# A change to a kernel

A Trainium2 kernel in Tile. Each change is traced through the code before it is run; then its result is given, and at the end why.

## The inputs

From the reference program:

~~~python
kernel_name = 'mk_conv_seq_d2_conv_nchw512_f4ee38'
~~~

The reference program's inputs, by name, type and shape:

~~~text
x: float32 [8, 512, 32, 32]
L0_conv_gn_weight: float32 [512]
L0_conv_gn_bias: float32 [512]
L0_conv_w_qkv: float32 [1536, 512]
L0_conv_b_qkv: float32 [1536]
L0_conv_w_proj: float32 [512, 512]
L0_conv_b_proj: float32 [512]
L1_conv_gamma: float32 [512]
L1_conv_beta: float32 [512]
L1_conv_q_w: float32 [512, 512]
L1_conv_q_b: float32 [512]
L1_conv_k_w: float32 [512, 512]
L1_conv_k_b: float32 [512]
L1_conv_v_w: float32 [512, 512]
L1_conv_v_b: float32 [512]
L1_conv_p_w: float32 [512, 512]
L1_conv_p_b: float32 [512]
~~~

## The kernel

This version passes the check below. Parts that the changes do not touch are left out, as marked.

~~~python
from contextlib import ExitStack
import concourse.bass as bass
import concourse.tile as tile
from concourse import mybir
from concourse.bass import ds, ts
from concourse.masks import make_identity
from concourse._compat import with_exitstack
F32 = mybir.dt.float32
I32 = mybir.dt.int32
AF = mybir.ActivationFunctionType
ALU = mybir.AluOpType
# ... lines 12 to 18 stand in the diff
def two_attention_blocks_kernel(
    ctx: ExitStack,
    tc: tile.TileContext,
    x: bass.AP,
    w: bass.AP,
    params: bass.AP,
    gmat: bass.AP,
    out: bass.AP,
):
    nc = tc.nc
    B, C, T = x.shape
    KC = C // P
    HT = T // 2
    NS = T // P
    const = ctx.enter_context(tc.tile_pool(name="const", bufs=1))
    small = ctx.enter_context(tc.tile_pool(name="small", bufs=3))
    par = const.tile([P, 4 * len(PARAMS)], F32, name="par")
    nc.scalar.dma_start(par, params)
    gm = const.tile([P, 2, P], F32, name="gm")
    nc.scalar.dma_start(gm, gmat.rearrange("l p m -> p l m"))
    ident = const.tile([P, P], F32, name="ident")
    make_identity(nc, ident)
    ones = const.tile([P, P], F32, name="ones")
    nc.vector.memset(ones, 1.0)
# ... lines 43 to 48 left out
    def matmul(*args, **kw):
        tc.keep_in_program_order(nc.tensor.matmul(*args, **kw))
    def transpose(*args):
        tc.keep_in_program_order(nc.tensor.transpose(*args))
    def pcols(name):
        i = 4 * PARAMS.index(name)
        return par[:, i : i + 4]
    def pcol(name, c):
        return pcols(name)[:, c : c + 1]
    ubias = const.tile([P, KC], F32, name="ubias")
    obias = [const.tile([P, KC], F32, name=f"obias{i}") for i in range(2)]
    dram = ctx.enter_context(tc.tile_pool(name="dram", bufs=1, space=bass.MemoryType.DRAM))
    products = {n: dram.tile([C, C], F32, name=f"product_{n}") for n in "mz"}
    weights = {"q": w[0], "k": w[1], "v": w[2], "p": w[3], **products}
    class GroupNorm:
        def __init__(self, layer, uid):
            self.layer, self.uid = layer, uid
            self.mv = small.tile([P, KC, 2], F32, tag="mv", name=f"mv_{uid}")
            self.st = [None] * KC
        def half_stats(self, c, half, xh):
            if self.st[c] is None:
                self.st[c] = small.tile([P, 2, 6], F32, tag="bnst", bufs=4, name=f"bnst_{self.uid}_{c}")
            nc.vector.bn_stats(self.st[c][:, half, :], xh)
        def end_stats(self, c):
            nc.vector.bn_aggr(self.mv[:, c, :], self.st[c])
        def stats(self, c, xt):
            for i in range(2):
                self.half_stats(c, i, xt[:, ts(i, HT)])
# ... lines 77 to 83 stand in the diff
            nc.vector.tensor_sub(d, mean, self.gmean)
            d2 = small.tile([P, KC], F32, tag="d2", name=f"d2_{self.uid}")
            nc.vector.tensor_mul(d2, d, d)
# ... lines 87 to 93 stand in the diff
            nc.gpsimd.tensor_tensor(rstd, ve, mhalf, ALU.pow)
            self.s = small.tile([P, KC], F32, tag="s", name=f"s_{self.uid}")
            nc.vector.tensor_mul(self.s, rstd, pcols(f"gn_w{self.layer}"))
            ms = small.tile([P, KC], F32, tag="ms", name=f"ms_{self.uid}")
            nc.vector.tensor_mul(ms, self.gmean, self.s)
            self.b = small.tile([P, KC], F32, tag="b", name=f"b_{self.uid}")
            nc.vector.tensor_sub(self.b, pcols(f"gn_b{self.layer}"), ms)
        def apply(self, engine, dst, src, c):
            s, b = self.s[:, c : c + 1], self.b[:, c : c + 1]
            if engine is nc.scalar:
                nc.scalar.activation(dst, src, AF.Identity, bias=b, scale=s)
            else:
                engine.tensor_scalar(dst, src, s, b, ALU.mult, ALU.add)
    def left_sums(lo, hi, s124, add, sub):
        n = len(lo)
        s1, s2, s4 = ([f(j) for j in range(n)] for f in s124)
        a11, a21, a12, a22 = [l[0] for l in lo], [l[1] for l in lo], [h[0] for h in hi], [h[1] for h in hi]
        steps = [lambda j=j: add(s1[j], a21[j], a22[j]) for j in range(n)]
        steps += [lambda j=j: sub(s2[j], s1[j], a11[j]) for j in range(n)]
        steps += [lambda j=j: sub(a21[j], a11[j], a21[j]) for j in range(n)]
        steps += [lambda j=j: sub(s4[j], a12[j], s2[j]) for j in range(n)]
        return {1: a11, 2: a12, 3: s4, 4: a22, 5: s1, 6: s2, 7: a21}, steps
    def right_sums(lo, hi, t124, sub):
# ... lines 117 to 128 stand in the diff
        wpool = ctx.enter_context(tc.tile_pool(name="wpool", bufs=3))
        upool = ctx.enter_context(tc.tile_pool(name="upool", bufs=1))
        rpool = ctx.enter_context(tc.tile_pool(name="rpool", bufs=2))
        rowpool = ctx.enter_context(tc.tile_pool(name="rows", bufs=3, space=bass.MemoryType.DRAM))
        spool = ctx.enter_context(tc.tile_pool(name="spill", bufs=2, space=bass.MemoryType.DRAM))
        ps_sc = ctx.enter_context(tc.tile_pool(name="ps_sc", bufs=3, space=bass.MemoryType.PSUM))
        ps_acc = ctx.enter_context(tc.tile_pool(name="ps_acc", bufs=2, space=bass.MemoryType.PSUM))
        def big_tile(name, shape=(P, T)):
            return big.tile(list(shape), F32, tag="big", name=name)
        def pair_tile(name):
            return big_tile(name, (P, 2, HT))
        def acc_tile(name):
            return ps_acc.tile([P, HT], F32, tag="acc", name=name)
        def sc_tile(name):
            return ps_sc.tile([P, 2, HT], F32, tag="sc", name=name)
        def load_x(b, c, what):
            t = big_tile(f"{what}_{b}_{c}")
            nc.sync.dma_start(t, x[b, c * P : (c + 1) * P, :])
            return t
        background = []
# ... lines 149 to 169 stand in the diff
                    elif p == 2:
                        done(i, 0, 0, ps["a"][:, i, :], None)
                    elif p == 6:
                        upper(u2, i, "u")
                    elif p == 7:
                        upper(u3, i, "w")
                        done(i, 1, 1, ps["c"][:, i, :], u3[i])
                    elif p == 4:
# ... lines 178 to 188 stand in the diff
        def prepare(n):
            t = wpool.tile([P, 7, 2, C // 2], F32, tag="w", name=f"prepare_{n}")
            half = lambda kh, mh: weights[n][ts(kh, C // 2), ts(mh, C // 2)].rearrange("(k p) m -> p k m", p=P)
            f = weight_factors(t)
            for p, kh, mh in ((1, 0, 0), (7, 0, 1), (4, 1, 1), (2, 1, 0)):
                nc.sync.dma_start(f[p], half(kh, mh))
            _, steps = left_sums(
                [(f[1], f[7])], [(f[2], f[4])], (lambda j: f[5], lambda j: f[6], lambda j: f[3]),
                nc.vector.tensor_add, nc.vector.tensor_sub,
            )
            return t, steps
# ... lines 200 to 205 left out
        def load_weight():
            if uses:
                n = uses.pop(0)
                t = wpool.tile([P, 7, 2, C // 2], F32, tag="w", name=f"w_{n}_{len(uses)}")
                nc.sync.dma_start(t, wdram[n])
                loaded.append((n, t))
        def weight(n):
            name, t = loaded.pop(0)
            assert name == n
            return weight_factors(t)
        def image_factors(h, uid):
            tiles = [pair_tile(f"t{i}_{uid}") for i in (1, 2, 4)]
            halves = lambda t: (t[:, :HT], t[:, HT:])
            return right_sums(
                [halves(t) for t in h[:2]], [halves(t) for t in h[2:]],
                [lambda j, t=t: t[:, j, :] for t in tiles], nc.vector.tensor_sub,
            )
# ... lines 223 to 236 stand in the diff
            def done(i, r, c, ps, u):
                dst = out[2 * c + i][:, :, ts(r, C // 2)]
                src = ps.rearrange("p (a b) -> p a b", a=2)
                if u is None:
                    nc.scalar.copy(dst, src)
                else:
                    nc.vector.tensor_add(dst, src, u.rearrange("p (a b) -> p a b", a=2))
            wino(name, mm, done, **kw)
            return out
        def biased(out, bias):
            def done(i, r, c, ps, u):
                oc = 2 * r + i
                dst = out[oc][:, ts(c, HT)]
                if u is None:
                    nc.scalar.activation(dst, ps, AF.Identity, bias=bias[:, oc : oc + 1])
                else:
                    nc.vector.scalar_tensor_tensor(dst, ps, bias[:, oc : oc + 1], u, ALU.add, ALU.add)
            return done
        def channel_tiles(name):
            return [big_tile(f"{name}_{c}") for c in range(KC)]
        def conv(wf, hf, bias, name, **kw):
            out = channel_tiles(name)
# ... lines 259 to 270 stand in the diff
            nc.gpsimd.tensor_tensor(all_recs, all_recs, rc, ALU.add)
            rows = rowpool.tile([2, 4, P], F32, tag="rows", name=f"rows_{uid}")
            nc.sync.dma_start(rows.rearrange("j i n -> i j n"), rc[0:P:32, :, :])
            if across:
                r = pair_tile(f"r_{uid}")
                for j in range(2):
                    row = rows[j : j + 1].rearrange("j i n -> j (i n)")
                    nc.sync.dma_start(r[:, j, :], row.to_broadcast([P, HT]))
            else:
                r = rpool.tile([P, HT], F32, tag="r", name=f"r_{uid}")
                for j in range(2):
                    row = rows[j : j + 1].rearrange("j i n -> j (i n)")
                    nc.sync.dma_start(r[ts(j, 64), :], row.to_broadcast([64, HT]))
# ... lines 284 to 336 stand in the diff
            flat = total.rearrange("p a b -> p (a b)")
            scale = C**-0.5
            tiles = {}
            halves = lambda t: (t[:, :HT], t[:, HT:])
            ef = {p: [] for p in range(1, 8)}
# ... lines 342 to 348 stand in the diff
                    s = 4 * c + 2 * j + i
                    dst = e[s][:, ts(r, HT)]
                    if u is None:
                        nc.scalar.activation(dst, ps, AF.Exp, scale=scale)
                    else:
                        nc.vector.tensor_add(dst, ps, u)
                        nc.scalar.activation(dst, dst, AF.Exp, scale=scale)
                    if (r, c) == (1, 0):
                        if s == 0:
                            background.append(lambda: nc.gpsimd.tensor_copy(flat, e[0]))
                        else:
                            background.append(lambda: nc.vector.tensor_add(flat, flat, e[s]))
                    elif (r, c) == (0, 1):
                        background.append(lambda: nc.vector.tensor_add(flat, flat, e[s]))
                        if i == 1:
                            t = [pair_tile(f"t{n}_{uid}_{j}") for n in (1, 2, 4)]
                            fs, steps = right_sums(
                                [halves(e[2 * j + n]) for n in range(2)], [halves(e[4 + 2 * j + n]) for n in range(2)],
                                [lambda n, t=t: t[:, n, :] for t in t], nc.vector.tensor_sub,
                            )
# ... lines 369 to 380 stand in the diff
                oc = 2 * row + i
                o = upool.tile([P, HT], F32, tag="o", bufs=2, name=f"o_{uid}_{oc}_{c}")
                if u is None:
                    nc.vector.tensor_mul(o, ps, r[:, c, :])
                else:
                    nc.vector.tensor_add(o, ps, u)
                    nc.vector.tensor_mul(o, o, r[:, c, :])
# ... lines 388 to 394 stand in the diff
                nc.sync.dma_start(ts_[h], w[i, ts(h, C // 2), :].rearrange("(kc p) o -> p kc o", p=P))
            return [ts_[kc // 2][:, kc % 2, :] for kc in range(KC)]
        def natural(wt, nm):
            ts_ = [pair_tile(f"nat{nm}_{h}") for h in range(2)]
            t = [ts_[o // 2][:, o % 2, :] for o in range(KC)]
# ... lines 400 to 406 stand in the diff
                    nc.scalar.copy(t[o], pt)
            return t
        def product(lhs, rhs, nm):
            ts_ = [pair_tile(f"prod{nm}_{h}") for h in range(2)]
# ... lines 411 to 417 stand in the diff
        def bias_product(dst, lhs, vec, add, nm):
# ... lines 419 to 425 stand in the diff
                    nc.vector.tensor_copy(dst[:, oc : oc + 1], ps[:, 0:1])
                else:
                    nc.vector.tensor_add(dst[:, oc : oc + 1], ps[:, 0:1], pcol(add, oc))
        def prologue():
            raw_k = raw("k", 5)
            raw_q = raw("q", 4)
            h0 = [load_x(0, c, "h0") for c in range(KC)]
            first = {n: prepare(n) for n in "vqk"}
            wk = natural(raw_k, "k")
            wq = natural(raw_q, "q")
# ... lines 436 to 441 stand in the diff
            norm.affine(acc_tile("gvar_0_0")[:, :KC])
            for c in range(KC):
                norm.apply(nc.scalar if c % 2 else nc.gpsimd, h0[c], h0[c], c)
# ... lines 445 to 456 stand in the diff
            x1 = [load_x(1, c, "x1") for c in range(KC)] if B > 1 else []
            norm1 = GroupNorm(0, "0_1")
# ... lines 459 to 464 stand in the diff
            bias_product(obias[1], raw_p, "bv1", "bp1", "o")
            bias_product(obias[0], raw("p0", 3), "bv0", "bp0", "o0")
            later = []
            for n in "pmz":
                t, steps = prepare(n)
                later.append(steps)
                later.append([lambda n=n, t=t: keep(n, t), load_weight])
            return v, q, k, norm1, later
        v, q, k, norm0, later = prologue()
        for b in range(B):
            more = b + 1 < B
            extra = [[] for _ in range(2 * 2 * KC)]
            for i, fs in enumerate(later):
                extra[i] += fs
            later = []
            if more:
                h0 = [load_x(b + 1, c, "h0") for c in range(KC)]
                hf0, steps = image_factors(h0, f"h0_{b + 1}")
                for c in range(KC):
# ... lines 484 to 502 stand in the diff
                run_background(len(background))
            norm1 = GroupNorm(1, f"1_{b}")
            def residual(i, r, c, ps, u):
                oc = 2 * r + i
                xh = xt[oc][:, ts(c, HT)]
                nc.vector.scalar_tensor_tensor(xh, ps, obias[0][:, oc : oc + 1], xh, ALU.add, ALU.add)
                if u is not None:
                    nc.vector.tensor_add(xh, xh, u)
# ... lines 511 to 519 stand in the diff
            affine = lambda: norm1.affine(acc_tile(f"gvar_1_{b}")[:, :KC])
            def normed():
# ... lines 522 to 549 stand in the diff
                for c in range(KC):
                    def ahead(c=c, b=b):
                        norm0.stats(c, load_x(b + 2, c, "ahead"))
                    background.append(ahead)
# ... lines 554 to 571 stand in the diff
            if more:
                q, k, v = ([None] * KC for _ in range(3))
                def fetch(i, c):
                    t = (pair_tile if i == 2 else big_tile)(f"{'qkv'[i]}0_{b + 1}_{c}_again")
                    nc.sync.dma_start(t.rearrange("p a b -> p (a b)") if i == 2 else t, spill[i, c])
# ... lines 577 to 584 stand in the diff
        ):
            extreme = small.tile([P, 1], F32, tag="extreme", name=f"extreme{i}")
            nc.vector.tensor_reduce(extreme, t, AX.XY, op)
            nc.vector.tensor_scalar(good[:, i : i + 1], extreme, limit, None, within)
# ... lines 589 to 595 stand in the diff
        qkpool = ctx.enter_context(tc.tile_pool(name="gqka", bufs=1))
        work = ctx.enter_context(tc.tile_pool(name="gwork", bufs=2))
        ps_sc = ctx.enter_context(tc.tile_pool(name="gps_sc", bufs=2, space=bass.MemoryType.PSUM))
        ps_acc = ctx.enter_context(tc.tile_pool(name="gps_acc", bufs=2, space=bass.MemoryType.PSUM))
        wpool = ctx.enter_context(tc.tile_pool(name="gw", bufs=2))
        def weight(n):
            t = wpool.tile([P, KC, C], F32, tag="w", name=f"g_w_{n}")
            nc.sync.dma_start(t, weights[n].rearrange("(kc p) o -> p kc o", p=P))
            return t
        def acc_tile(name):
            return ps_acc.tile([P, HT], F32, tag="acc", name=name)
        def normed(layer, xt):
            norm = GroupNorm(layer, f"general_{layer}")
            for c in range(KC):
                norm.stats(c, xt[c])
            norm.group_mean(acc_tile(f"g_gmean_{layer}")[:, :KC])
            norm.affine(acc_tile(f"g_gvar_{layer}")[:, :KC])
            h = [imgs.tile([P, T], F32, tag=f"h{c}", name=f"g_h{layer}_{c}") for c in range(KC)]
# ... lines 614 to 616 left out
        def by_channel(wt, h, biases, name):
            t = [qkpool.tile([P, T], F32, tag=f"{name}{oc}", name=f"g_{name}_{oc}") for oc in range(KC)]
            for oc in range(KC):
                for th in range(2):
                    ps = acc_tile(f"g_ps_{name}_{oc}_{th}")
                    for kc in range(KC):
                        nc.tensor.matmul(
                            ps, wt[:, kc, ts(oc, P)], h[kc][:, ts(th, HT)], start=(kc == 0), stop=(kc == KC - 1)
                        )
                    nc.vector.tensor_scalar(t[oc][:, ts(th, HT)], ps, biases[:, oc : oc + 1], None, ALU.add)
            return t
        def by_token(wt, h, name):
            t = qkpool.tile([P, NS, C], F32, tag="v", name=f"g_{name}")
            for s in range(NS):
                ps = acc_tile(f"g_ps_{name}_{s}")
                for kc in range(KC):
                    nc.tensor.matmul(ps, h[kc][:, ts(s, P)], wt[:, kc, :], start=(kc == 0), stop=(kc == KC - 1))
                nc.vector.tensor_copy(t[:, s, :], ps)
            return t
        def softmax_transposed(score, scale, uid):
            sc = ps_sc.tile([P, T], F32, tag="sc", name=f"g_sc_{uid}")
            for sh in range(2):
                score(sc[:, ts(sh, HT)], sh)
            top = work.tile([P, 1], F32, tag="top", name=f"g_top_{uid}")
            nc.vector.tensor_reduce(top, sc, AX.X, ALU.max)
            ntop = work.tile([P, 1], F32, tag="ntop", name=f"g_ntop_{uid}")
            nc.vector.tensor_scalar(ntop, top, -scale, None, ALU.mult)
            e = work.tile([P, T], F32, tag="e", name=f"g_e_{uid}")
            rsum = work.tile([P, 1], F32, tag="rsum", name=f"g_rsum_{uid}")
            nc.scalar.activation(e, sc, AF.Exp, bias=ntop, scale=scale, accum_out=rsum)
# ... lines 647 to 649 left out
            eT = work.tile([P, NS, P], F32, tag="eT", name=f"g_eT_{uid}")
            for g in range(NS // 4):
                pt = acc_tile(f"g_tr_{uid}_{g}")
                for j in range(4):
                    nc.tensor.transpose(pt[:, ts(j, P)], e[:, ts(4 * g + j, P)], ident)
                nc.vector.tensor_copy(eT[:, ts(g, 4), :], pt.rearrange("p (a b) -> p a b", a=4))
# ... lines 656 to 659 left out
        h = normed(0, xt)
        q = by_channel(weight("q"), h, pcols("bq0"), "q")
        k = by_channel(weight("k"), h, pcols("bk0"), "k")
        v = by_token(weight("v"), h, "v0")
        a = [qkpool.tile([P, T], F32, tag=f"a{c}", name=f"g_a_{c}") for c in range(KC)]
        for hp in range(KC):
            for t in range(NS):
                ps = acc_tile(f"g_av0_{hp}_{t}")
                for j in range(2):
                    rows = slice(j * 64, (j + 1) * 64)
                    def score(dst, sh, rows=rows):
                        nc.tensor.matmul(dst, q[hp][rows, ts(t, P)], k[hp][rows, ts(sh, HT)], start=True, stop=True)
                    eT = softmax_transposed(score, (C // 8) ** -0.5, f"0_{hp}_{t}_{j}")
                    for s in range(NS):
                        nc.tensor.matmul(
                            ps[rows, :P], v[:, s, hp * P + j * 64 : hp * P + (j + 1) * 64], eT[:, s, :],
                            start=(s == 0), stop=(s == NS - 1),
                        )
                nc.vector.tensor_copy(a[hp][:, ts(t, P)], ps[:, :P])
        wp = weight("p")
        for oc in range(KC):
            for th in range(2):
                ps = acc_tile(f"g_ps_p_{oc}_{th}")
                for kc in range(KC):
                    nc.tensor.matmul(
                        ps, wp[:, kc, ts(oc, P)], a[kc][:, ts(th, HT)], start=(kc == 0), stop=(kc == KC - 1)
                    )
                xh = xt[oc][:, ts(th, HT)]
                nc.vector.scalar_tensor_tensor(xh, ps, obias[0][:, oc : oc + 1], xh, ALU.add, ALU.add)
        h = normed(1, xt)
        g = by_channel(weight("m"), h, ubias, "q")
        z = by_token(weight("z"), h, "z1")
        for t in range(NS):
            def score(dst, sh):
                for kc in range(KC):
                    nc.tensor.matmul(
                        dst, g[kc][:, ts(t, P)], h[kc][:, ts(sh, HT)], start=(kc == 0), stop=(kc == KC - 1)
                    )
            eT = softmax_transposed(score, C**-0.5, f"1_{t}")
            for c in range(KC):
                ps = acc_tile(f"g_av1_{t}_{c}")
                for s in range(NS):
                    nc.tensor.matmul(
                        ps[:, :P], z[:, s, ts(c, P)], eT[:, s, :], start=(s == 0), stop=(s == NS - 1)
                    )
                xq = xt[c][:, ts(t, P)]
                nc.vector.scalar_tensor_tensor(xq, ps[:, :P], obias[1][:, c : c + 1], xq, ALU.add, ALU.add)
# ... lines 707 to 715 left out
def kernel(**inputs):
# ... lines 717 to 720 left out
    B, C, H, W = x.shape
    NH, KC = 8, C // P
    w0 = np.asarray(inputs["L0_conv_w_qkv"]).reshape(NH, 3, C // NH, C).transpose(1, 3, 0, 2).reshape(3, C, C)
    b0 = np.asarray(inputs["L0_conv_b_qkv"]).reshape(NH, 3, C // NH).transpose(1, 0, 2).reshape(3, C)
# ... lines 725 to 733 left out
    for i, n in enumerate((C // 32, C // 8)):
        for g in range(P // n):
            gmat[i, g * n : (g + 1) * n, g * n : (g + 1) * n] = 1.0 / n
    arrays = {
        "in_x": np.ascontiguousarray(x.reshape(B, C, H * W)),
# ... lines 739 to 743 left out
    args = [nc.dram_tensor(n, a.shape, mybir.dt.from_np(a.dtype), kind="ExternalInput").ap() for n, a in arrays.items()]
    args.append(nc.dram_tensor("out", (B, C, H * W), F32, kind="ExternalOutput").ap())
# ... lines 746 to 748 left out
    return np.asarray(r.results[0]["out"]).reshape(B, C, H, W)
~~~

## The check

Each version is built for the chip and then run in the instruction-level simulator with its race detector on. The run must end, and the outputs must be finite and agree with the reference within bounds. A version can fail by a data race, a semaphore race, a deadlock, NaN or inf, wrong values, a read of memory that it has not written, or a refusal by the build. The simulator fills memory that was never written with NaN and refuses most reads of bytes that still belong to an earlier tile. Tile gives a tile its slot at its first write; tiles of one tag take their slots in the order in which the code first writes them, while other ready work may be reordered; a deadlock over slots is found when the kernel is built.

## Change 1, to the kernel above

~~~diff
--- before.py
+++ after.py
@@ -12,7 +12,7 @@
 AX = mybir.AxisListType
 P = 128
 EPS = 1e-5
-NBIG = 33
+NBIG = 32
 RECIPROCALS_MIN, RECIPROCALS_MAX = 1e-20, 1e20
 PARAMS = ["gn_w0", "gn_b0", "bq0", "bk0", "bv0", "bp0", "gn_w1", "gn_b1", "bq1", "bk1", "bv1", "bp1"]
 @with_exitstack
@@ -77,7 +77,7 @@
             self.end_stats(c)
         def group_mean(self, ps):
             mean, var = self.mv[:, :, 0], self.mv[:, :, 1]
-            nc.tensor.matmul(ps, gm[:, self.layer, :], mean, start=True, stop=True)
+            matmul(ps, gm[:, self.layer, :], mean, start=True, stop=True)
             self.gmean = small.tile([P, KC], F32, tag="gmean", name=f"gmean_{self.uid}")
             nc.vector.tensor_copy(self.gmean, ps)
             d = small.tile([P, KC], F32, tag="d", name=f"d_{self.uid}")
@@ -87,7 +87,7 @@
             self.dv = small.tile([P, KC], F32, tag="dv", name=f"dv_{self.uid}")
             nc.vector.tensor_add(self.dv, d2, var)
         def affine(self, ps):
-            nc.tensor.matmul(ps, gm[:, self.layer, :], self.dv, start=True, stop=True)
+            matmul(ps, gm[:, self.layer, :], self.dv, start=True, stop=True)
             ve = small.tile([P, KC], F32, tag="ve", name=f"ve_{self.uid}")
             nc.vector.tensor_scalar(ve, ps, EPS, None, ALU.add)
             rstd = small.tile([P, KC], F32, tag="rstd", name=f"rstd_{self.uid}")
@@ -117,12 +117,10 @@
         n = len(lo)
         t1, t2, t4 = ([f(j) for j in range(n)] for f in t124)
         b11, b12, b21, b22 = [l[0] for l in lo], [l[1] for l in lo], [h[0] for h in hi], [h[1] for h in hi]
-        steps = []
-        for j in range(n):
-            steps.append(lambda j=j: sub(t1[j], b12[j], b11[j]))
-            steps.append(lambda j=j: sub(t2[j], b22[j], t1[j]))
-            steps.append(lambda j=j: sub(b12[j], b22[j], b12[j]))
-            steps.append(lambda j=j: sub(t4[j], b21[j], t2[j]))
+        steps = [lambda j=j: sub(t1[j], b12[j], b11[j]) for j in range(n)]
+        steps += [lambda j=j: sub(t2[j], b22[j], t1[j]) for j in range(n)]
+        steps += [lambda j=j: sub(b12[j], b22[j], b12[j]) for j in range(n)]
+        steps += [lambda j=j: sub(t4[j], b21[j], t2[j]) for j in range(n)]
         return {1: b11, 2: b21, 3: b22, 4: t4, 5: t1, 6: t2, 7: b12}, steps
     def main_path(ctx):
         big = ctx.enter_context(tc.tile_pool(name="big", bufs=NBIG))
@@ -149,21 +147,25 @@
         def run_background(n):
             for _ in range(min(n, len(background))):
                 background.pop(0)()
-        def wino(uid, mm, done, order=(1, 2, 6, 5, 7, 4, 3), hooks=(), back=2):
+        tail = []
+        def finish():
+            while tail:
+                tail.pop(0)()
+        def wino(uid, mm, done, middle=(6, 2, 5, 7), hooks=(), after=(), back=2):
             hooks = list(hooks)
             ps, t1, u2, u3 = {}, {}, {}, {}
             bank = {1: "a", 2: "a", 6: "b", 7: "b", 4: "b", 5: "c", 3: "c"}
-            ran = set()
             def u_tile(what, i):
-                return upool.tile([P, HT], F32, tag=f"{what}{i}", name=f"{what}{i}_{uid}")
+                return upool.tile([P, HT], F32, tag=f"{what}{i}", bufs=2 if what == "t" else 1, name=f"{what}{i}_{uid}")
             def upper(t, i, what):
                 t[i] = u_tile(what, i)
                 nc.vector.tensor_add(t[i], ps["b"][:, i, :], t1[i])
-            for p in order:
-                if bank[p] not in ps:
+            def step(p):
+                start = bank[p] not in ps
+                if start:
                     ps[bank[p]] = sc_tile(f"ps{bank[p]}_{uid}")
                 for i in range(2):
-                    mm(p, i, ps[bank[p]][:, i, :], bank[p] not in ran)
+                    mm(p, i, ps[bank[p]][:, i, :], start)
                     if p == 1:
                         t1[i] = u_tile("t", i)
                         nc.scalar.copy(t1[i], ps["a"][:, i, :])
@@ -178,11 +180,14 @@
                         done(i, 1, 0, ps["b"][:, i, :], t1[i])
                     elif p == 3:
                         done(i, 0, 1, ps["c"][:, i, :], u2[i])
-                ran.add(bank[p])
                 run_background(back)
-                if hooks:
-                    for f in hooks.pop(0):
-                        f()
+                for f in hooks.pop(0) if hooks else ():
+                    f()
+            step(1)
+            finish()
+            for p in middle:
+                step(p)
+            tail.extend([lambda: step(4), lambda: step(3), *after])
         wdram = {n: dram.tile([P, 7, 2, C // 2], F32, name=f"sums_{n}") for n in weights}
         def weight_factors(t):
             return {p: t[:, p - 1, :, :] for p in range(1, 8)}
@@ -223,14 +228,14 @@
         def by_channel(wf, hf, uid, done, **kw):
             def mm(p, i, ps, start):
                 for k in range(2):
-                    nc.tensor.matmul(ps, wf[p][:, k, ts(i, P)], hf[p][k], start=start and k == 0, stop=k == 1, skip_group_check=True)
+                    matmul(ps, wf[p][:, k, ts(i, P)], hf[p][k], start=start and k == 0, stop=k == 1, skip_group_check=True)
             wino(uid, mm, done, **kw)
         def by_token(wf, hf, name, **kw):
             out = [big_tile(f"{name}_{j}", (P, 2, C)) for j in range(NS // 2)]
             def mm(p, i, ps, start):
                 for jj in range(2):
                     for k in range(2):
-                        nc.tensor.matmul(
+                        matmul(
                             ps[:, ts(jj, C // 2)], hf[p][k][:, ts(2 * i + jj, P)], wf[p][:, k, :],
                             start=start and (jj, k) == (0, 0), stop=(jj, k) == (1, 1), skip_group_check=True,
                         )
@@ -259,12 +264,9 @@
             by_channel(wf, hf, name, biased(out, bias), **kw)
             return out
         def reciprocals(total, uid, across):
-            if across:
-                sums = acc_tile(f"sums_{uid}")[:, : 2 * P].rearrange("p (a b) -> p a b", a=2)
-            else:
-                sums = sc_tile(f"sums_{uid}")[:, 0, : 2 * P].rearrange("p (a b) -> p a b", a=2)
+            sums = acc_tile(f"sums_{uid}")[:, : 2 * P].rearrange("p (a b) -> p a b", a=2)
             for i in range(4):
-                nc.tensor.matmul(sums[ts(i, 32), :, :], ones[:, :32], total[:, :, ts(i, P)], start=True, stop=True)
+                matmul(sums[ts(i, 32), :, :], ones[:, :32], total[:, :, ts(i, P)], start=True, stop=True)
             rc = rpool.tile([P, 2, P], F32, tag="rc", name=f"rc_{uid}")
             nc.vector.reciprocal(rc, sums)
             nc.vector.tensor_tensor(low_recs, low_recs, rc, ALU.min)
@@ -284,53 +286,44 @@
             return r
         def attention0(b, q, k, v, extra):
             a = channel_tiles(f"a0_{b}")
-            ending = []
-            NB = 4
+            scaled = None
             for hp in range(KC):
                 for tb in range(2):
                     uid = f"0_{b}_{hp}_{tb}"
                     total = pair_tile(f"sum_{uid}")
+                    es = []
+                    for s in range(NS):
+                        sc = sc_tile(f"sc_{uid}_{s}")
+                        for j in range(2):
+                            matmul(
+                                sc[:, j, :], k[hp][ts(j, 64), ts(s, P)], q[hp][ts(j, 64), ts(tb, HT)],
+                                start=True, stop=True,
+                            )
+                        e = pair_tile(f"e_{uid}_{s}")
+                        nc.scalar.activation(e, sc, AF.Exp, scale=(C // 8) ** -0.5)
+                        if s == 1:
+                            nc.vector.tensor_add(total, es[0], e)
+                        elif s > 1:
+                            nc.vector.tensor_add(total, total, e)
+                        es.append(e)
+                    for f in extra.pop(0) if extra else ():
+                        f()
+                    if scaled:
+                        scaled()
                     av = acc_tile(f"av_{uid}")
-                    prev = None
-                    for part in range(NS // NB):
-                        es = []
-                        for s in range(part * NB, (part + 1) * NB):
-                            sc = sc_tile(f"sc_{uid}_{s}")
-                            for j in range(2):
-                                nc.tensor.matmul(
-                                    sc[:, j, :],
-                                    k[hp][j * 64 : (j + 1) * 64, ts(s, P)],
-                                    q[hp][j * 64 : (j + 1) * 64, ts(tb, HT)],
-                                    start=True, stop=True,
-                                )
-                            e = pair_tile(f"e_{uid}_{s}")
-                            nc.scalar.activation(e, sc, AF.Exp, scale=(C // 8) ** -0.5)
-                            if s == 1:
-                                nc.vector.tensor_add(total, prev, e)
-                            elif s > 1:
-                                nc.vector.tensor_add(total, total, e)
-                            prev = e
-                            es.append(e)
-                        if ending:
-                            ending.pop(0)()
-                        for f in extra.pop(0) if extra else ():
-                            f()
-                        for s in range(part * NB, (part + 1) * NB):
-                            for j in range(2):
-                                nc.tensor.matmul(
-                                    av[j * 64 : (j + 1) * 64, :],
-                                    v[s // 2][:, s % 2, hp * P + j * 64 : hp * P + (j + 1) * 64],
-                                    es[s - part * NB][:, j, :],
-                                    start=(s == 0), stop=(s == NS - 1),
-                                )
-                    r = {}
-                    def sums(uid=uid, total=total, r=r):
-                        r[0] = reciprocals(total, uid, False)
+                    for s in range(NS):
+                        for j in range(2):
+                            matmul(
+                                av[ts(j, 64), :], v[s // 2][:, s % 2, hp * P + j * 64 : hp * P + (j + 1) * 64],
+                                es[s][:, j, :], start=(s == 0), stop=(s == NS - 1),
+                            )
+                    for f in extra.pop(0) if extra else ():
+                        f()
+                    r = reciprocals(total, uid, False)
                     def scaled(hp=hp, tb=tb, av=av, r=r):
-                        nc.vector.tensor_mul(a[hp][:, ts(tb, HT)], av, r[0])
-                    ending += [sums, scaled]
+                        nc.vector.tensor_mul(a[hp][:, ts(tb, HT)], av, r)
             assert not extra
-            return a, ending
+            return a, scaled
         def scores1(b, gf, hf, uid):
             e = [big_tile(f"e_{uid}_{s}") for s in range(NS)]
             total = pair_tile(f"sum_{uid}")
@@ -342,7 +335,7 @@
             for j in range(2):
                 def mm(p, i, ps, start):
                     for k in range(2):
-                        nc.tensor.matmul(
+                        matmul(
                             ps, hf[p][k][:, ts(2 * j + i, P)], gf[p][k], start=start and k == 0, stop=k == 1, skip_group_check=True
                         )
                 def done(i, r, c, ps, u):
@@ -369,12 +362,12 @@
                             for p in fs:
                                 ef[p] += fs[p]
                             background.extend(steps)
-                wino(f"sc_{uid}_{j}", mm, done)
+                wino(f"sc_{uid}_{j}", mm, done, middle=(6, 2, 5, 7) if j else (2, 5, 6, 7))
             return e, total, ef
         def values1(b, zf, ef, r, xt, uid, hooks):
             def mm(p, i, ps, start):
                 for k in range(4):
-                    nc.tensor.matmul(
+                    matmul(
                         ps, zf[p][k // 2][:, k % 2, ts(i, P)], ef[p][k], start=start and k == 0, stop=k == 3, skip_group_check=True
                     )
             def done(i, row, c, ps, u):
@@ -388,7 +381,7 @@
                 xh = xt[oc][:, ts(c, HT)]
                 nc.vector.scalar_tensor_tensor(xh, o, obias[1][:, oc : oc + 1], xh, ALU.add, ALU.add)
                 nc.sync.dma_start(out[b, oc * P : (oc + 1) * P, ts(c, HT)], xh)
-            wino(f"av_{uid}", mm, done, hooks=hooks)
+            wino(f"av_{uid}", mm, done, middle=(2, 5, 6, 7), hooks=hooks, back=4)
         def raw(n, i):
             ts_ = [pair_tile(f"raw{n}_{h}") for h in range(2)]
             for h in range(2):
@@ -400,7 +393,7 @@
             for o in range(KC):
                 pt = acc_tile(f"tr_w{nm}_{o}")
                 for kc in range(KC):
-                    nc.tensor.transpose(pt[:, ts(kc, P)], wt[kc][:, ts(o, P)], ident)
+                    transpose(pt[:, ts(kc, P)], wt[kc][:, ts(o, P)], ident)
                 if o % 2 == 0:
                     nc.vector.tensor_copy(t[o], pt)
                 else:
@@ -411,7 +404,7 @@
             for ic in range(KC):
                 ps = acc_tile(f"ps_w{nm}_{ic}")
                 for kc in range(KC):
-                    nc.tensor.matmul(ps, lhs[kc][:, ts(ic, P)], rhs[kc], start=(kc == 0), stop=(kc == KC - 1))
+                    matmul(ps, lhs[kc][:, ts(ic, P)], rhs[kc], start=(kc == 0), stop=(kc == KC - 1))
                 nc.scalar.copy(ts_[ic // 2][:, ic % 2, :], ps)
             for h in range(2):
                 nc.sync.dma_start(products[nm][ts(h, C // 2), :].rearrange("(kc p) o -> p kc o", p=P), ts_[h])
@@ -419,7 +412,7 @@
             for oc in range(KC):
                 ps = acc_tile(f"ps_b{nm}_{oc}")
                 for kc in range(KC):
-                    nc.tensor.matmul(
+                    matmul(
                         ps[:, 0:1], lhs[kc][:, ts(oc, P)], pcol(vec, kc), start=(kc == 0), stop=(kc == KC - 1)
                     )
                 if add is None:
@@ -436,6 +429,8 @@
             norm = GroupNorm(0, "0_0")
             for c in range(KC):
                 norm.stats(c, h0[c])
+            for f in first["v"][1]:
+                f()
             product(wq, wk, "m")
             norm.group_mean(acc_tile("gmean_0_0")[:, :KC])
             bias_product(ubias, wk, "bq1", None, "u")
@@ -445,12 +440,11 @@
             raw_v = raw("v", 6)
             raw_p = raw("p", 7)
             hf, steps = image_factors(h0, "h0_0")
-            for n in "vqk":
-                background.extend(first[n][1][:2])
-                if n == "v":
-                    background.extend(steps)
-                background.extend(first[n][1][2:])
-            v = by_token(weight_factors(first["v"][0]), hf, "v0_0", back=6)
+            background.extend(steps)
+            for n in "qk":
+                background.extend(first[n][1])
+            v = by_token(weight_factors(first["v"][0]), hf, "v0_0", middle=(2, 5, 6, 7), back=4)
+            finish()
             run_background(len(background))
             for n in "vqk":
                 keep(n, first[n][0])
@@ -459,6 +453,7 @@
             background.extend(lambda c=c: norm1.stats(c, x1[c]) for c in range(len(x1)))
             q = conv(weight_factors(first["q"][0]), hf, pcols("bq0"), "q0_0")
             k = conv(weight_factors(first["k"][0]), hf, pcols("bk0"), "k0_0")
+            finish()
             norm1.group_mean(acc_tile("gmean_0_1")[:, :KC])
             product(natural(raw_v, "v"), raw_p, "z")
             norm1.affine(acc_tile("gvar_0_1")[:, :KC])
@@ -484,19 +479,19 @@
                     extra[2 + c].append(lambda c=c: norm0.apply(nc.scalar, h0[c], h0[c], c))
                 for i, f in enumerate(steps):
                     extra[8 + i].append(f)
-            a, ending = attention0(b, q, k, v, extra)
+            a, scaled = attention0(b, q, k, v, extra)
             xt = [load_x(b, c, "x") for c in range(KC)]
             af, steps = image_factors(a, f"a_{b}")
-            ends = [[ending[0]], [ending[1], lambda: background.extend(steps)]]
+            ends = [[], [scaled, lambda: background.extend(steps)]]
             spill = None
             if more:
                 spill = spool.tile([3, KC, P, T], F32, tag="spill", name=f"spill_{b}")
                 def store(i, tiles):
                     for c in range(KC):
                         nc.sync.dma_start(spill[i, c], tiles[c].rearrange("p a b -> p (a b)") if i == 2 else tiles[c])
-                vn = by_token(weight("v"), hf0, f"v0_{b + 1}", hooks=ends)
-                load_weight()
-                store(2, vn)
+                vn = by_token(
+                    weight("v"), hf0, f"v0_{b + 1}", hooks=ends, after=[load_weight, lambda: store(2, vn)]
+                )
             else:
                 for f in sum(ends, []):
                     f()
@@ -511,9 +506,7 @@
                 background.append(lambda: norm1.half_stats(oc, c, xh))
                 if c == 1 - r:
                     background.append(lambda: norm1.end_stats(oc))
-            by_channel(weight("p"), af, f"p_{b}", residual)
-            load_weight()
-            run_background(len(background))
+            by_channel(weight("p"), af, f"p_{b}", residual, after=[load_weight])
             h1 = channel_tiles(f"h1_{b}")
             hf1, steps1 = image_factors(h1, f"h1_{b}")
             mean = lambda: norm1.group_mean(acc_tile(f"gmean_1_{b}")[:, :KC])
@@ -522,28 +515,33 @@
                 for c in range(KC):
                     norm1.apply((nc.scalar, nc.gpsimd)[c % 2] if more else (nc.scalar, nc.vector)[c % 2], h1[c], xt[c], c)
             if more:
-                qn = conv(weight("q"), hf0, pcols("bq0"), f"q0_{b + 1}", hooks=[[mean], [], [affine], [normed]])
-                load_weight()
-                store(0, qn)
-                background.extend(steps1)
-                kn = conv(weight("k"), hf0, pcols("bk0"), f"k0_{b + 1}")
-                load_weight()
-                store(1, kn)
+                all_background = lambda: run_background(len(background))
+                hooks = [[], [all_background], [mean], [affine], [normed, lambda: background.extend(steps1)]]
+                qn = conv(
+                    weight("q"), hf0, pcols("bq0"), f"q0_{b + 1}", hooks=hooks,
+                    after=[load_weight, lambda: store(0, qn)],
+                )
+                kn = conv(
+                    weight("k"), hf0, pcols("bk0"), f"k0_{b + 1}", after=[load_weight, lambda: store(1, kn)]
+                )
+                run_background(len(background))
             else:
+                finish()
+                run_background(len(background))
                 mean()
                 affine()
                 normed()
                 background.extend(steps1)
-            run_background(len(background))
-            g = conv(weight("m"), hf1, ubias, f"g1_{b}")
-            load_weight()
+                run_background(len(background))
+            g = conv(
+                weight("m"), hf1, ubias, f"g1_{b}", after=[load_weight, lambda: background.extend(gsteps)]
+            )
             stiles = [pair_tile(f"sg{i}_{b}") for i in (1, 2, 4)]
             halves = lambda t: (t[:, :HT], t[:, HT:])
-            gf, steps = left_sums(
+            gf, gsteps = left_sums(
                 [halves(t) for t in g[:2]], [halves(t) for t in g[2:]],
                 [lambda j, t=t: t[:, j, :] for t in stiles], nc.vector.tensor_add, nc.vector.tensor_sub,
             )
-            background.extend(steps)
             e, total, ef = scores1(b, gf, hf1, f"1_{b}")
             if b + 2 < B:
                 norm0 = GroupNorm(0, f"0_{b + 2}")
@@ -554,18 +552,18 @@
             state = {}
             def sums():
                 state["r"] = reciprocals(total, f"1_{b}", True)
-            z = by_token(weight("z"), hf1, f"z1_{b}", hooks=[[], [], [], [], [sums]], back=3)
-            load_weight()
+            z = by_token(
+                weight("z"), hf1, f"z1_{b}", hooks=[[], [], [], [], [sums]], back=3, after=[load_weight, lambda: background.extend(zsteps)],
+            )
             run_background(len(background))
             if b + 2 < B:
                 norm0.group_mean(acc_tile(f"gmean_0_{b + 2}")[:, :KC])
             stiles = [big_tile(f"sz{i}_{b}", (P, 2, 2, C // 2)) for i in (1, 2, 4)]
             halves = lambda t: (t[:, :, : C // 2], t[:, :, C // 2 :])
-            zf, steps = left_sums(
+            zf, zsteps = left_sums(
                 [halves(t) for t in z[:2]], [halves(t) for t in z[2:]],
                 [lambda j, t=t: t[:, j, :, :] for t in stiles], nc.vector.tensor_add, nc.vector.tensor_sub,
             )
-            background.extend(steps)
             hooks = [[] for _ in range(7)]
             if b + 2 < B:
                 hooks[0].append(lambda: norm0.affine(acc_tile(f"gvar_0_{b + 2}")[:, :KC]))
@@ -577,8 +575,9 @@
                     (q, k, v)[i][c] = t
                 order = [(0, 0), (1, 0)] + [(2, c) for c in range(KC)] + [(i, c) for c in range(1, KC) for i in range(2)]
                 for n, (i, c) in enumerate(order):
-                    hooks[2 + n // 3].append(lambda i=i, c=c: fetch(i, c))
+                    hooks[(2, 4, 5, 6)[n // 3]].append(lambda i=i, c=c: fetch(i, c))
             values1(b, zf, ef, state["r"], xt, f"1_{b}", hooks)
+            finish()
         good = small.tile([P, 2], F32, tag="good", name="good")
         for i, (t, op, limit, within) in enumerate(
             ((low_recs, ALU.min, RECIPROCALS_MIN, ALU.is_ge), (all_recs, ALU.add, RECIPROCALS_MAX, ALU.is_le))
@@ -589,7 +588,7 @@
         both = small.tile([P, 1], F32, tag="both", name="both")
         nc.vector.tensor_mul(both, good[:, 0:1], good[:, 1:2])
         ps = acc_tile("ps_good")
-        nc.tensor.matmul(ps[0:1, 0:1], both, ones[:, 0:1], start=True, stop=True)
+        matmul(ps[0:1, 0:1], both, ones[:, 0:1], start=True, stop=True)
         nc.vector.tensor_scalar(flag, ps[0:1, 0:1], -1.0, float(P), ALU.mult, ALU.add)
     def general_path(b, ctx):
         imgs = ctx.enter_context(tc.tile_pool(name="gimg", bufs=1))
~~~

### Trace

**Step 1. The hunks in order.**
- `NBIG` goes from 33 to 32, so tag `big` has 32 slots of 4 KiB per partition.
- `group_mean` and `affine` call the program-order `matmul`, as do all main-path matmuls and transposes.
- `right_sums` lists its steps by kind: two t1, two t2, two b12, two t4.
- `wino` now runs step 1, then `finish()`, then `middle`, and leaves steps 4 and 3 in `tail`. Tag `t` gets `bufs=2`.
- `reciprocals` always takes its sums from tag `acc`.
- `attention0` holds eight e tiles per group and issues `scaled` one group later.
- `scores1` gets a `middle` per j; `values1` gets a `middle` and `back=4`.
- The prologue runs v's sums directly and adds `finish()` calls.
- The batch loop moves loads, stores, `gsteps` and `zsteps` into `after`, and shifts hooks.
- `ps_good` uses `matmul`.

**Step 2. Space.** `big` drops by 4 KiB. Tags `t0` and `t1` each gain one [P, 512] F32 buffer, 2 KiB each, so 4 KiB. The net change is zero. PSUM is 3 × 2 banks for `sc` plus 2 for `acc`, which makes 8, the number the Trainium skill's PSUM page gives.

**Step 3. Does 32 hold attention0?** In the first group q, k, v and h0 take 16, `total` 1 and e 8, which is 25. In the last group q[3] and k[3] take 2, v 4, h0 with its three sums 7, `a` 4, `total` and e 9: 26. Group n+1 writes its e tiles after group n's `av` matmuls in PE order. No cycle shows.

**Step 4. Accumulator tiles in attention0.** The order is `av_n`, `sums_n`, the next scores, `scaled` for n, then `av_{n+1}`. `reciprocal` frees `sums_n` and `scaled` frees `av_n`, both written before `av_{n+1}`. `extra` has 2·2·4 = 16 entries, popped twice in each of 8 groups, so `assert not extra` holds.

**Step 5. Banks and scratch inside `wino`.** Bank a carries products 1 and 2, b carries 6, 7 and 4, c carries 5 and 3. Both middles have 5 and 6 before 7, which `done(i, 1, 1, ps["c"][:, i, :], u3[i])` needs. `start = bank[p] not in ps` is taken before the tile is made and holds for both i, each i having its own 2 KiB bank. The next wino's step 1 writes a new `t` while the old one is needed by the deferred 4; `bufs=2` covers that. The u and w tiles are rewritten only after `finish()`.

**Step 6. Are factors ready on the non-deferred side?** In the prologue v has `back=4`: after step 1 t1 and t2 are traced, after step 2 b12 and t4, and steps 5, 6 and 7 follow. For projection p, the six steps run after vn's 2, 5 and 7, and p's step 1 runs the last two before step 6. In values1, `zsteps` joins in `finish()`; step 2 runs four, so s1 and s2 precede steps 5 and 6, and step 5 runs the rest before 7. These close.

**Step 7. Names used late in the batch loop.** `store(2, vn)`, `store(0, qn)`, `store(1, kn)`, `gsteps` and `zsteps` run inside the following wino. By then each name is bound by its assignment, and `b` has not advanced because values1 is followed by `finish()`.

**Step 8. Which values do the deferred steps of scores1 see?** The code is `for j in range(2):`, then `def mm(p, i, ps, start):` with `hf[p][k][:, ts(2 * j + i, P)]`, and `def done(i, r, c, ps, u):` with `s = 4 * c + 2 * j + i`. Neither signature has a `j=j`. Both read the one variable j of `scores1` when called. Formerly all seven products ran inside the call, so j was right.

Trip j = 0: step 1 runs, g's tail is finished, and 2, 5, 6 and 7 run with j = 0. Then `tail.extend([lambda: step(4), lambda: step(3), *after])` stores the rest and the call returns. The loop sets j = 1 and calls wino again. Its step 1 runs, and `finish()` then runs the first trip's step 4 and step 3, now with j = 1.

**Step 9. What those steps do.** Step 4 adds to the first trip's bank b a product of token blocks 2 and 3 instead of 0 and 1. It then calls `done(i, 1, 0, ...)` with s = 2 and 3. So `e[2]` and `e[3]` get their second halves, and `e[0]` and `e[1]` never get theirs. Step 3 likewise writes the first halves of `e[6]` and `e[7]` instead of `e[4]` and `e[5]`.

**Step 10. The running sum.** The only initial write of `flat` is `nc.gpsimd.tensor_copy(flat, e[0])`, queued if `s == 0` under `(r, c) == (1, 0)`. With s = 2 and 3 the else branch is queued: `nc.vector.tensor_add(flat, flat, e[s])`. `run_background(2)` at the end of that step 4 issues both. `total` has no earlier writer in the printed lines, and lines 342 to 348 are shown in the hunk without one. The add also reads all of `e[2]`, whose first half is only written by the second trip's step 2, after `finish()`. Both operands therefore cover bytes not written by their tile.

The second trip's tail, run in z's wino, also has j = 1 and gives s = 2, 3, 6 and 7. The copy from `e[0]` is never issued at all. `ef` is also built twice from `e[2]`, `e[3]`, `e[6]` and `e[7]`.

**Step 11. Remaining places.** In qn's hooks, `all_background` comes after step 6, later than p's tail, so the statistics precede `mean`. Scores hold about 30 big tiles: xt 4, hf1 7, gf 7, e 8, `total` 1, and 3 sums. Weight loads stay two ahead: `weight("p")` is taken with p already in `loaded`.

**Step 12. Weighing.** The late-bound j is certain on every schedule and every batch. Its first effect is the add that reads `total` and the first half of `e[2]` before any write. Those bytes are NaN if fresh, or an earlier tile's if the slot was used, so the unwritten read should come before any NaN in an output and before wrong values. The forecast is a failure by a read of memory that was never written or belongs to another tile.

Verdict before the run: it reads memory that it has not written, or goes out of bounds (chance of passing: 3 in 100).

### Result

The version read memory that it had not written, or went out of bounds.

~~~text
RuntimeError: Attempt to read data for sbuf tensor sum_1_0_1777 (id: 303) accessed memory that's potentially conflicting with
  - h0_1_1_689 (line 135, id: 113)
~~~

## Trying a fix

Steps 8 to 10 found this. `sum_1_0` is `total` of `scores1` for b = 0, read through `flat` without `tensor_copy(flat, e[0])`; its slot still holds `h0_1_1`. Both `mm` and `done` must keep their trip's j when `tail` runs them; binding it there keeps the deferral.

~~~diff
--- before.py
+++ after.py
@@ -334,10 +334,10 @@
             ef = {p: [] for p in range(1, 8)}
             for j in range(2):
-                def mm(p, i, ps, start):
+                def mm(p, i, ps, start, j=j):
                     for k in range(2):
                         matmul(
                             ps, hf[p][k][:, ts(2 * j + i, P)], gf[p][k], start=start and k == 0, stop=k == 1, skip_group_check=True
                         )
-                def done(i, r, c, ps, u):
+                def done(i, r, c, ps, u, j=j):
                     s = 4 * c + 2 * j + i
                     dst = e[s][:, ts(r, HT)]
~~~

Trip 0's deferred step 4 now queues the copy from `e[0]` before every add, and step 3 completes `e[4]` and `e[5]`. The second trip's adds and sums are all issued before `sums` and `values1`. No tile is added, and about 30 of 32 big slots are held at that point. What remains is a slot deadlock or another fault that the early stop hid; neither shows in the printed order, so a pass is likely. Chance of passing: 89 in 100.

The patched version passed the check.

The patched version passed, as forecast. The run confirms that binding `j` per trip lets the deferred steps fill their own halves of `e` and issue the copy before the adds; it was not run on a chip. The patch cures the fault and adds no ordering: `tail`, the deferral and 32 slots stay. Binding only one of `mm` and `done` was not tried.

## Why change 1 failed

The deciding rule is Python's binding of closures, read from the code: a free variable is looked up when the closure is called, so the steps that `tail` runs during the second trip or after the loop see `j` = 1. A default argument is one way to hold the value of the trip that made the closure. Before the change all seven products ran inside the `wino` call, while `j` was still right.

The refusal of stale bytes is the check's. A chip would be harmed too: the sum starts from stale bytes, `e[0]` and `e[1]` lack their second halves, and wrong token blocks are multiplied (not run).

The trace in hindsight. Step 8 decided it, with steps 9 and 10 following the index to the uninitialised `total`; these steps hold. Recounted: s = 2 and 3 in step 4, 6 and 7 in step 3; 16 + 1 + 8 = 25 and 2 + 4 + 7 + 4 + 9 = 26 big tiles; 16 `extra` entries for 8 groups popped twice. The result settles the doubt between a stale read and NaN or wrong values as the first failure. Step 11's weight claim, "Weight loads stay two ahead", rested on left-out lines, and its "about 30" was an estimate. The patched version passed, so the check found no second fault behind the first.

To carry over. When a change defers work that used to run inside a loop body, check every closure the deferred call reaches for loop variables, and evaluate its indices with the values in force when it finally runs, including which branch makes the initial write.
